# A change to a kernel

A Trainium2 kernel in raw Bass. Each change is traced through the code before it is run; then its result is given, and at the end why.

## The inputs

From the reference program:

~~~python
kernel_name = 'mk_seq_postln_d1_jaxref_r4_b59cee'
_drawn_inputs = setup_inputs
def setup_inputs(seed: int=0):
    np.random.seed(seed)
    _w = jnp.asarray
    def _L0_attn_setup():
        import jax, jax.numpy as jnp
        import numpy as np
        IN_FEATURES = 512
        HEAD_NUM = 64
        D = IN_FEATURES // HEAD_NUM
        SCALE = float(np.sqrt(D))
        key = jax.random.key(seed)
        ks = jax.random.split(key, 9)
        F = IN_FEATURES
        x = jax.random.normal(ks[0], (4, 256, F), dtype=jnp.float32)
        w = lambda k: jax.random.normal(k, (F, F), dtype=jnp.float32) * 0.02
        b = lambda k: jax.random.normal(k, (F,), dtype=jnp.float32) * 0.01
        return {'x': x, 'Wq': w(ks[1]), 'bq': b(ks[2]), 'Wk': w(ks[3]), 'bk': b(ks[4]), 'Wv': w(ks[5]), 'bv': b(ks[6]), 'Wo': w(ks[7]), 'bo': b(ks[8])}
    _L0_attn_in = _L0_attn_setup()
    def _L0_ffn_setup():
        import jax, jax.numpy as jnp
        import numpy as np
        TOPK = 6
        CAP = 256
        ROUTE_SCALE = 1.0
        key = jax.random.key(seed)
        k = jax.random.split(key, 6)
        B, T, C = (2, 512, 512)
        E, H, HS = (64, 64, 128)
        std = 0.01
        return {'x': jax.random.normal(k[0], (B, T, C), jnp.float32), 'w_gate': jax.random.normal(k[1], (C, E), jnp.float32) * std, 'w_shared_up': jax.random.normal(k[2], (C, 2 * HS), jnp.float32) * std, 'w_shared_down': jax.random.normal(k[3], (HS, C), jnp.float32) * std, 'w_up': jax.random.normal(k[4], (E, C, 2 * H), jnp.float32) * std, 'w_down': jax.random.normal(k[5], (E, H, C), jnp.float32) * std}
    _L0_ffn_in = _L0_ffn_setup()
    _d = {'L0_attn_x': _L0_attn_in['x'], 'L0_attn_Wq': _L0_attn_in['Wq'], 'L0_attn_bq': _L0_attn_in['bq'], 'L0_attn_Wk': _L0_attn_in['Wk'], 'L0_attn_bk': _L0_attn_in['bk'], 'L0_attn_Wv': _L0_attn_in['Wv'], 'L0_attn_bv': _L0_attn_in['bv'], 'L0_attn_Wo': _L0_attn_in['Wo'], 'L0_attn_bo': _L0_attn_in['bo'], 'L0_ffn_w_gate': _L0_ffn_in['w_gate'], 'L0_ffn_w_shared_up': _L0_ffn_in['w_shared_up'], 'L0_ffn_w_shared_down': _L0_ffn_in['w_shared_down'], 'L0_ffn_w_up': _L0_ffn_in['w_up'], 'L0_ffn_w_down': _L0_ffn_in['w_down']}
    _x0 = _d['L0_attn_x']
    _d['L0_attn_x'] = jax.random.normal(jax.random.fold_in(jax.random.key(seed), 1), (1, 2048, 512), dtype=_x0.dtype)
    del _x0
    return _d
def setup_inputs(seed=0):
    import zlib
    import numpy as np
    out = dict(_drawn_inputs(seed))
    spreads = {}
    factors = {'L0_attn_Wq': 8.0,
     'L0_attn_bq': 8.0,
     'L0_attn_Wk': 8.0,
     'L0_attn_bk': 8.0,
     'L0_attn_Wv': 7.693,
     'L0_attn_bv': 8.0,
     'L0_attn_Wo': 6.288,
     'L0_attn_bo': 5.907,
     'L0_ffn_w_gate': 8.0,
     'L0_ffn_w_shared_up': 8.0,
     'L0_ffn_w_shared_down': 8.0,
     'L0_ffn_w_up': 8.0,
     'L0_ffn_w_down': 8.0}
    for name, (base, spread) in spreads.items():
        noise = np.random.default_rng([zlib.crc32(name.encode()), seed]).standard_normal(out[name].shape)
        drawn = base * np.exp(spread * noise) if base else spread * noise
        out[name] = jnp.asarray(drawn.astype(out[name].dtype))
    for name, factor in factors.items():
        out[name] = (out[name] * factor).astype(out[name].dtype)
    return out
~~~

## The kernel

This version passes the check below. Parts that the changes do not touch are left out, as marked.

~~~python
from contextlib import ExitStack
from itertools import zip_longest
import numpy as np
import concourse.bass as bass
from concourse import mybir
F32 = mybir.dt.float32
F32R = mybir.dt.float32r
BF16 = mybir.dt.bfloat16
U32 = mybir.dt.uint32
ALU = mybir.AluOpType
ACT = mybir.ActivationFunctionType
AX = mybir.AxisListType
P = 128
BANK = 512
class Counter:
    def __init__(self, handle):
        self.handle, self.count = handle, 0
    def add(self, n):
        self.count += n
        return (self, self.count)
class Queue:
    def __init__(self):
        self.ops, self.seen = [], {}
    def wait(self, *marks):
        for mark in marks:
            if mark is None:
                continue
            counter, value = mark
            if self.seen.get(id(counter), 0) < value:
                self.seen[id(counter)] = value
                self.ops.append(lambda e, h=counter.handle, v=value: e.wait_ge(h, v))
    def do(self, op, counter=None, by=1):
        if counter is None:
            self.ops.append(op)
            return None
        self.ops.append(lambda e, h=counter.handle: op(e).then_inc(h, by))
        return counter.add(by)
    def run(self, e):
        for op in self.ops:
            op(e)
def build(nc, x, Wq, bq, Wk, bk, Wv, bv, Wo, bo, w_gate, w_sup, w_sdown, w_up, w_down, out):
    _, T, C = x.shape
    D = 64
    H = C // D
    SCALE = float(np.sqrt(8.0))
    E = w_gate.shape[1]
    HE = w_down.shape[1]
    HS = w_sdown.shape[0]
    TOPK, CAP, EPS = 6, 256, 1e-5
    KC = C // P
    NT = T // P
    QC = 256
    QT = QC // P
    NCH = T // QC
    HALF = T // 2
    KT4 = T // P // 4
    SKIP = 1 << 17
    ctx = ExitStack()
    with ctx:
        def sb(name, shape, dt=F32, stack=ctx):
            return stack.enter_context(nc.sbuf_tensor(name, shape, dt))
        def counter(name):
            return Counter(ctx.enter_context(nc.semaphore(name)))
        def hbm(name, shape, dt=F32):
            return nc.dram_tensor(name, shape, dt).ap()
# ... lines 66 to 69 left out
        slots = [ctx.enter_context(nc.psum_tensor(f"slot{i}", [P, 2 * BANK], F32)) for i in range(3)]
        pv_acc = ctx.enter_context(nc.psum_tensor("pv_acc", [P, BANK], F32))
        misc = ctx.enter_context(nc.psum_tensor("misc", [P, BANK], F32))
        slot_free = [[], [], []]
        slot_turn = [0]
        def take_slot():
            i = slot_turn[0] % 3
            slot_turn[0] += 1
            return i, slots[i]
        ident = sb("ident", [P, P])
        slot_of = sb("slot_of", [P, NT, TOPK], U32)
        weight_of = sb("weight_of", [P, NT, TOPK])
        half_neg = sb("half_neg", [P, 1])
        att = ExitStack()
        rows_first = ExitStack()
        stage = [sb(f"stage{i}", [P, 2, C], F32, rows_first) for i in range(4)]
        stage_gap = sb("stage_gap", [P, 4, T], F32, rows_first)
        stage += [sb(f"stage{i}", [P, 2, C], F32, rows_first) for i in range(4, NT // 2)]
        rows_first.close()
        k_stack = sb("k_stack", [P, H, T], F32R, att)
        early = ExitStack()
        raw_k = ExitStack()
        w_raw = [sb("w_raw0", [P, KC, C], F32, raw_k)]
        raw_k.close()
        q_hi = [sb("q_hi0", [P, 2 * BANK], F32R, early)]
        q_lo = [sb("q_lo0", [P, 2 * BANK], F32R, early)]
        w_raw += [sb(f"w_raw{i}", [P, KC, C], F32, early) for i in (1, 2)]
        q_hi.append(sb("q_hi1", [P, 2 * BANK], F32R, early))
        q_lo.append(sb("q_lo1", [P, 2 * BANK], F32R, early))
        x_lo = sb("x_lo", [P, NT, KC, P], F32R, early)
        early.close()
        v_pair = sb("v_pair", [P, NT, H, P], F32R, att)
        wo_sb = sb("wo_sb", [P, KC, C], F32, att)
        wg_sb = sb("wg_sb", [P, KC, E], F32, att)
        bo_all = sb("bo_all", [P, C], F32, att)
        before = sb("before", [P, P], BF16, att)
        ones_bf = sb("ones_bf", [P, P], BF16, att)
        iota_e = sb("iota_e", [P, E], F32, att)
        count_so_far = sb("count_so_far", [P, E], BF16, att)
        pro = ExitStack()
        x_hi = sb("x_hi", [P, NT, KC, P], F32R, pro)
        w_hi, w_lo = [None] * 2, [None] * 2
        w_hi[0], w_lo[0] = (sb(name, [P, KC, C], F32R, pro) for name in ("w_hi0", "w_lo0"))
        v_rows = ExitStack()
        bv_all = sb("bv_all", [P, C], F32, v_rows)
        v_gap = sb("v_gap", [P, C], F32, v_rows)
        v_plain = [sb(f"v_plain{i}", [P, 2, C], F32, v_rows) for i in range(2)]
        v_rows.close()
        w_hi[1], w_lo[1] = (sb(name, [P, KC, C], F32R, pro) for name in ("w_hi1", "w_lo1"))
        zeros = sb("zeros", [P, C // 2], F32, pro)
        bias_k = sb("bias_k", [P, KC], F32, pro)
        bias_q = sb("bias_q", [P, KC], F32, pro)
        pro.close()
        prob = sb("prob", [P, 2, QT, T], F32, att)
        p_hi = [sb(f"p_hi{i}", [P, 4, QC], F32R, att) for i in range(2)]
        p_lo = [sb(f"p_lo{i}", [P, 4, QC], F32R, att) for i in range(2)]
        q_stack = [sb(f"q_stack{i}", [P, 2, QC], F32R, att) for i in range(2)]
        row_min = sb("row_min", [P, 2, QT, 2], F32, att)
        row_sum = sb("row_sum", [P, 2, QT, 2], F32, att)
        row_inv = sb("row_inv", [P, QT], F32, att)
        scaled = sb("scaled", [P, QC], F32, att)
        moved = sb("moved", [P, QC], F32, att)
        feats = sb("feats", [P, H // 2, QC], F32, att)
        resid = [sb(f"resid{i}", [P, C], F32, att) for i in range(QT)]
        x1_t = sb("x1_t", [P, KC, P], F32, att)
        small = sb("small", [P, 40], F32, att)
        stats, top_sum, top_f = small[:, 0:6], small[:, 6:7], small[:, 7:13]
# ... lines 137 to 145 left out
        NB, NY = 5, 3
# ... lines 147 to 153 left out
        up_hi = [sb(f"up_hi{i}", [P, KC, 2 * HE], F32R) for i in range(2)]
        up_lo = [sb(f"up_lo{i}", [P, KC, 2 * HE], F32R) for i in range(2)]
        sup_hi = sb("sup_hi", [P, KC, 2 * HS], F32R)
        sup_lo = sb("sup_lo", [P, KC, 2 * HS], F32R)
        gate_e = [sb(f"gate_e{i}", [P, CAP]) for i in range(2)]
        gate_g = [sb(f"gate_g{i}", [P, CAP]) for i in range(2)]
        hid = [sb(f"hid{i}", [P, CAP]) for i in range(2)]
        y_out = [sb(f"y_out{i}", [P, 2, C]) for i in range(NY)]
        base = sb("base", [P, NT, C])
        NG, NF = 24, 4
        got = [sb(f"got{i}", [P, C]) for i in range(NG)]
        f_stats = sb("f_stats", [P, 2, 6])
        f_mv = sb("f_mv", [P, NT, 2])
        f_rstd = sb("f_rstd", [P, NT])
        final = [sb(f"final{i}", [P, C]) for i in range(NF)]
        pe, act, dve, pool, sp = Queue(), Queue(), Queue(), Queue(), Queue()
        c_pe = {n: counter(f"pe_{n}") for n in ("fill", "scores", "turned", "pv", "misc")}
        c_act = {n: counter(f"act_{n}") for n in ("hi", "exp", "misc")}
        c_dve = {n: counter(f"dve_{n}") for n in ("min", "lo", "chain")}
        c_pool = {n: counter(f"pool_{n}") for n in ("const", "chain", "lo")}
        d = {n: counter(f"dma_{n}") for n in (
            "wk", "wq", "wv", "bias", "bv", "once", "zero", "qst0", "qst1", "moved", "feats", "resid0", "resid1", "sup", "x0", "x1", "x2", "x3", "x4", "x5", "x6", "x7",
            "q0", "q1", "st", "r0", "r1", "r2", "r3", "r4", "y0", "y1", "y2", "o0", "o1", "o2", "o3")}
        d_got = [counter(f"dma_got{i}") for i in range(NG)]
        def chain(op):
            dve.wait((c_dve["chain"], c_dve["chain"].count))
            return dve.do(op, c_dve["chain"])
        def pool_chain(op):
            pool.wait((c_pool["chain"], c_pool["chain"].count))
            return pool.do(op, c_pool["chain"])
        def bank_product(dst, pairs, start=True, stop=True):
            for n, (a, b) in enumerate(pairs[:-1]):
                pe.do(lambda e, a=a, b=b, n=n: e.matmul(dst, a, b, start=start and n == 0, stop=False))
            a, b = pairs[-1]
            return lambda e: e.matmul(dst, a, b, start=start and len(pairs) == 1, stop=stop)
        pool.do(lambda e: e.memset(ident[:, :], 0.0), c_pool["const"])
        pool.wait((c_pool["const"], 1))
        ident_ready = pool.do(lambda e: e.affine_select(
            out=ident[:, :], in_=ident[:, :], compare_op=ALU.not_equal, fill=1.0, base=0,
            pattern=[[-1, P]], channel_multiplier=1), c_pool["const"])
        zeros_ready = pool.do(lambda e: e.memset(zeros[:, :], 0.0), c_pool["const"])
        pool.do(lambda e: e.memset(half_neg[:, :], -0.5))
        pool.do(lambda e: e.memset(count_so_far[:, :], 0.0))
        pool.do(lambda e: e.iota(iota_e[:, :], [[1, E]], base=0, channel_multiplier=0,
                                 allow_small_or_imprecise_dtypes=True))
        ones_ready = pool.do(lambda e: e.memset(ones_bf[:, :], 1.0), c_pool["const"])
        pool.wait(ones_ready)
        consts = pool.do(lambda e: e.affine_select(
            out=before[:, :], in_=ones_bf[:, :], compare_op=ALU.is_gt, fill=0.0, base=0,
            pattern=[[1, P]], channel_multiplier=-1), c_pool["const"])
        def w_view(w):
            return w.rearrange("(k p) n -> p k n", p=P)
        x_rows = x.rearrange("b (g t p) n -> (b g) p t n", t=2, p=P)
        def load_x(groups):
            return [sp.do(lambda e, g=g: e.dma_start(stage[g][:, :, :], x_rows[g]), d[f"x{g}"], 16) for g in groups]
        x_landed = load_x(range(2))
        wk_in = sp.do(lambda e: e.dma_start(w_raw[0][:, :, :], w_view(Wk)), d["wk"], 16)
        x_landed += load_x(range(2, NT // 2))
        for b, t in ((bk, bias_k), (bq, bias_q)):
            bias_in = sp.do(lambda e, b=b, t=t: e.dma_start(t[:, :], b), d["bias"], 16)
        wq_in = sp.do(lambda e: e.dma_start(w_raw[1][:, :, :], w_view(Wq)), d["wq"], 16)
        wv_in = sp.do(lambda e: e.dma_start(w_raw[2][:, :, :], w_view(Wv)), d["wv"], 16)
        def split_weights(i, landed, *free):
            act.wait(landed, *free)
            rounded = act.do(lambda e: e.activation(w_hi[i % 2][:, :, :], w_raw[i][:, :, :], ACT.Copy), c_act["hi"])
            dve.wait(rounded)
            return dve.do(lambda e: e.tensor_tensor(
                w_lo[i % 2][:, :, :], w_raw[i][:, :, :], w_hi[i % 2][:, :, :].bitcast(F32), ALU.subtract), c_dve["lo"])
        w_split, x_split = [], []
        def turn_x(g):
            i, slot = take_slot()
            view = slot[:, :].rearrange("p (t k q) -> p t k q", t=2, k=KC)
            pe.wait(ident_ready, x_landed[g], *slot_free[i])
            for t in range(2):
                for k in range(KC):
                    last = (lambda e, g=g, t=t, k=k, view=view: e.transpose(
                        view[:, t, k, :], stage[g][:, t, k * P:(k + 1) * P], ident[:, :]))
                    if (t, k) == (1, KC - 1):
                        x_read = pe.do(last, c_pe["fill"])
                    else:
                        pe.do(last)
            act.wait(x_read)
            tiles = slice(2 * g, 2 * g + 2)
            rounded = act.do(lambda e, view=view, tiles=tiles: e.activation(x_hi[:, tiles, :, :], view, ACT.Copy), c_act["hi"])
            dve.wait(rounded)
            x_split.append(dve.do(lambda e, view=view, tiles=tiles: e.tensor_tensor(
                x_lo[:, tiles, :, :], view, x_hi[:, tiles, :, :].bitcast(F32), ALU.subtract), c_dve["lo"]))
            slot_free[i] = [x_split[-1]]
        turn_x(0)
# ... lines 243 to 246 left out
        sp.wait(zeros_ready)
        zero_row = zeros[:, :].unsqueeze(1).to_broadcast([P, 4, C // 2])
        disp_pieces = disp_hbm.rearrange("(g p t) (u n) -> g p (t u) n", p=P, t=2, u=2)
        zero_pieces = [lambda e, g=g: e.dma_start(disp_pieces[g], zero_row) for g in range(E * CAP // (P * 2))]
        def zero_some(count):
            for _ in range(count):
                if zero_pieces:
                    sp.do(zero_pieces.pop(0), d["zero"], 16)
        q_stored = [None] * 2
        def three_products(a, b):
            return [(a[0], b[0]), (a[0], b[1]), (a[1], b[0])]
        for n_w, (name, bias) in enumerate((("k", bias_k), ("q", bias_q))):
            halves = range(T // (2 * BANK))
            for g, pair in ([(g, pair) for g in halves for pair in range(H // 2)] if name == "k" else
                            [(g, pair) for pair in range(H // 2) for g in halves]):
                if len(x_split) < NT // 2:
# ... lines 263 to 273 left out
                if name == "k":
                    zero_some(4)
                    for odd in range(2):
                        h, hi, lo = 2 * pair + odd, slice(odd * D, (odd + 1) * D), slice((1 - odd) * D, (2 - odd) * D)
                        act.wait(made, bias_in)
                        rounded = act.do(lambda e, h=h, hi=hi, slot=slot, tok=tok, bias=bias, pair=pair: e.activation(
                            k_stack[hi, h, tok], slot[hi, :], ACT.Identity, bias=bias[hi, pair:pair + 1]), c_act["hi"])
                        dve.wait(rounded)
                        slot_free[i] = [dve.do(lambda e, h=h, hi=hi, lo=lo, slot=slot, tok=tok, bias=bias, pair=pair:
                                              e.scalar_tensor_tensor(
                            out=k_stack[lo, h, tok], in0=slot[hi, :], scalar=bias[hi, pair:pair + 1],
                            in1=k_stack[hi, h, tok].bitcast(F32), op0=ALU.add, op1=ALU.subtract), c_dve["lo"])]
                else:
                    zero_some(2)
                    qh, ql = q_hi[g % 2], q_lo[g % 2]
                    act.wait(made, bias_in, q_stored[g % 2])
                    rounded = act.do(lambda e, slot=slot, bias=bias, pair=pair, qh=qh: e.activation(
                        qh[:, :], slot[:, :], ACT.Identity, bias=bias[:, pair:pair + 1]), c_act["hi"])
                    dve.wait(rounded)
                    slot_free[i] = [dve.do(lambda e, slot=slot, bias=bias, pair=pair, qh=qh, ql=ql: e.scalar_tensor_tensor(
                        out=ql[:, :], in0=slot[:, :], scalar=bias[:, pair:pair + 1],
                        in1=qh[:, :].bitcast(F32), op0=ALU.add, op1=ALU.subtract), c_dve["lo"])]
                    sp.wait(*slot_free[i])
                    for part, src in ((0, qh), (1, ql)):
                        q_stored[g % 2] = sp.do(lambda e, src=src, part=part, pair=pair, tok=tok: e.dma_start(
                            q_hbm[pair, part, :, tok], src[:, :].bitcast(F32)), d[f"qst{g % 2}"], 16)
                if (name, g, pair) == ("k", 1, 0):
                    w_split.append(split_weights(1, wq_in))
            if name == "k":
                w_split.append(split_weights(2, wv_in, made))
                for a, b in ((wo_sb[:, :, :], w_view(Wo)), (wg_sb[:, :, :], w_view(w_gate)),
                             (bo_all[:, :], bo.partition_broadcast(P))):
                    once_in = sp.do(lambda e, a=a, b=b: e.dma_start(a, b), d["once"], 16)
        sp.wait(made)
        bv_in = sp.do(lambda e: e.dma_start(bv_all[:, :], bv.partition_broadcast(P)), d["bv"], 16)
        v_split = [[], []]
        for g in range(NT // 2):
            zero_some(2)
            i, slot = take_slot()
            pe.wait(w_split[2], *slot_free[i])
            for t in range(2):
                last = bank_product(slot[:, t * BANK:(t + 1) * BANK], [ab for k in range(KC) for ab in three_products(
                    [xt[:, 2 * g + t, k, :] for xt in (x_hi, x_lo)], [w[0][:, k, :] for w in (w_hi, w_lo)])])
                made = pe.do(last, c_pe["fill"])
            vp = v_plain[g % 2]
            dve.wait(made, bv_in, *v_split[g % 2])
            added = dve.do(lambda e, slot=slot, vp=vp: e.tensor_tensor(
                vp[:, :, :], slot[:, :].rearrange("p (t n) -> p t n", t=2),
                bv_all[:, :].unsqueeze(1).to_broadcast([P, 2, C]), ALU.add), c_dve["chain"])
            slot_free[i] = [added]
            act.wait(added)
            for t in range(2):
                src = vp[:, t, :].rearrange("p (h c) -> p h c", h=H)
                rounded = act.do(lambda e, g=g, t=t, src=src: e.activation(
                    v_pair[:, 2 * g + t, :, 0:D], src, ACT.Copy), c_act["hi"])
            pool.wait(rounded)
            dve.wait(rounded)
            for t in range(2):
                src = vp[:, t, :].rearrange("p (h c) -> p h c", h=H)
                op = (lambda e, g=g, t=t, src=src: e.tensor_tensor(
                    v_pair[:, 2 * g + t, :, D:P], src, v_pair[:, 2 * g + t, :, 0:D].bitcast(F32), ALU.subtract))
                v_split[g % 2].append(dve.do(op, c_dve["lo"]) if t else pool_chain(op))
        def barrier():
            marks = [(c, c.count) for c in (*c_pe.values(), *c_act.values(), *c_dve.values(), *c_pool.values(),
                                            *d.values()) if c.count]
            for q in (pe, act, dve, pool, sp):
                q.wait(*marks)
        groups = [(c, h) for c in range(NCH) for h in range(H)]
        q_in, q_read = {}, [None] * 2
        lowest, exp_done, t_read, hi_done, lo_done, pv_read = {}, {}, {}, {}, {}, [None] * 2
        copy_read = {}
        misc_free = [None]
        pv_free = [None]
        def load_q(m):
            c, h = groups[m]
            sp.wait(q_read[m % 2])
            src = q_hbm[h // 2, :, (h % 2) * D:(h % 2 + 1) * D, c * QC:(c + 1) * QC].rearrange("s c q -> c s q")
            for half in (slice(0, D), slice(D, P)):
                q_in[m] = sp.do(lambda e, half=half: e.dma_start(q_stack[m % 2][half, :, :].bitcast(F32), src),
                                d[f"q{m % 2}"], 16)
        def scores(m, u):
# ... lines 355 to 359 left out
            for n in range(2):
                pe.wait(*slot_free[i][:n + 1])
                for part in range(2):
# ... lines 363 to 366 left out
                    if (n, part) == (1, 1):
                        made = pe.do(op, c_pe["scores"])
                    else:
                        pe.do(op)
            q_read[m % 2] = made
            return i, slot, made
        def keep_scores(m, u, i, slot, made):
            half, j = divmod(u, QT)
            dve.wait(made, t_read.get((m - 2, half)), copy_read.get((m - 2, half)))
            first = 3.0e38 if half == 0 else row_min[:, m % 2, j, 0:1]
            if half:
                dve.wait((c_dve["min"], c_dve["min"].count))
            low = dve.do(lambda e: e.tensor_scalar(
                prob[:, m % 2, j, half * HALF:(half + 1) * HALF], slot[:, :], -1.0 / SCALE, first, ALU.mult, ALU.min,
                accum_out=row_min[:, m % 2, j, half:half + 1]), c_dve["min"])
            slot_free[i] = [low]
            lowest[m, j] = low
        def raise_exp(m, u):
            half, j = divmod(u, QT)
            act.wait(lowest[m, j])
            exp_done[m, j, half] = act.do(lambda e: e.activation(
                prob[:, m % 2, j, half * HALF:(half + 1) * HALF], prob[:, m % 2, j, half * HALF:(half + 1) * HALF],
                ACT.Exp, bias=row_min[:, m % 2, j, 1:2], scale=-1.0,
                accum_out=row_sum[:, m % 2, j, half:half + 1]), c_act["exp"])
        def turn(m, u):
# ... lines 392 to 418 left out
        def split_lo(u, i, view):
            b = u % 2
            for half in range(2 - u % 2):
                dve.wait(hi_done[b, half])
                two = slice(2 * half, 2 * half + 2)
                lo_done[b, half] = dve.do(lambda e, two=two: e.tensor_tensor(
                    p_lo[b][:, two, :], view[:, two, :], p_hi[b][:, two, :].bitcast(F32), ALU.subtract), c_dve["lo"])
            slot_free[i] = [lo_done[b, 0], slot_free[i][0] if u % 2 else lo_done[b, 1]]
        def times_v(m, u):
            c, h = groups[m]
# ... lines 429 to 431 left out
            for t in range(4):
                pe.wait(hi_done[b, t // 2], lo_done[b, t // 2])
                for part, src in enumerate((p_hi[b], p_lo[b])):
# ... lines 435 to 438 left out
                    if (t, part) == (3, 1):
                        pv_read[b] = pe.do(op, c_pe["pv"])
                    else:
                        pe.do(op)
        inv_done = {}
        inverted = {}
        def invert_sums(m):
            dve.wait(*(exp_done[m, j, 1] for j in range(QT)))
            chain(lambda e: e.tensor_tensor(row_inv[:, :], row_sum[:, m % 2, :, 0], row_sum[:, m % 2, :, 1], ALU.add))
            inverted[m] = chain(lambda e: e.reciprocal(row_inv[:, :], row_inv[:, :]))
        def spread_inverse(m):
            pe.wait(inverted[m], misc_free[0])
            for j in range(QT):
                made = pe.do(lambda e, j=j: e.transpose(
                    misc[:, j * P:(j + 1) * P], row_inv[:, j:j + 1].to_broadcast([P, P]), ident[:, :]), c_pe["misc"])
            act.wait(made, feats_done.get(m - 1))
            inv_done[m] = act.do(lambda e: e.activation(scaled[:, :], misc[:, 0:QC], ACT.Copy), c_act["misc"])
            misc_free[0] = inv_done[m]
        feats_read, feats_done, moved_done = [None], {}, [None]
        def finish_group(m):
            dve.wait(inv_done[m], pv_read[1], moved_done[0])
            pv_free[0] = done = dve.do(lambda e: e.tensor_tensor(
                scaled[:, :], pv_acc[:, 0:QC], scaled[:, :], ALU.mult), c_dve["chain"])
            sp.wait(done)
            return done, sp.do(lambda e: e.dma_start(moved[0:D, :], scaled[D:P, :]), d["moved"], 16)
        def join_halves(m, done, lo_in):
            pair, odd = divmod(groups[m][1], 2)
            target = moved[0:D, :] if odd else feats[0:D, pair, :]
            pool.wait(done, lo_in, feats_read[0])
            moved_done[0] = feats_done[m] = pool_chain(lambda e: e.tensor_tensor(
                target, scaled[0:D, :], moved[0:D, :], ALU.add))
            if odd:
                sp.wait(feats_done[m])
                moved_done[0] = feats_done[m] = sp.do(lambda e: e.dma_start(
                    feats[D:P, pair, :], target), d["feats"], 16)
        x_tiles = x.rearrange("b (t p) n -> (b t) p n", p=P)
        x1_stored, scattered, counted = [None], [None], [None]
        scat_counters = [counter("dma_scat")]
        resid_free = [[]] * QT
        resid_in, biased = {}, {}
        def load_resid(c, j):
            sp.wait(*resid_free[j])
            resid_in[j] = sp.do(lambda e: e.dma_start(resid[j][:, :], x_tiles[c * QT + j]), d[f"resid{j}"], 16)
        def bias_resid(j):
            pool.wait(resid_in[j])
            biased[j] = pool_chain(lambda e: e.tensor_tensor(resid[j][:, :], resid[j][:, :], bo_all[:, :], ALU.add))
        def chunk_end(c):
            def steps(count):
                yield from [None] * (2 * count)
            def project(j):
                pe.wait(feats_done[c * H + H - 1], feats_done[c * H + H - 2], misc_free[0])
                made = pe.do(bank_product(misc[:, :], [
                    (feats[:, k, j * P:(j + 1) * P], wo_sb[:, k, :]) for k in range(KC)]), c_pe["misc"])
                feats_read[0] = made
                return made
            def add_resid(j, made):
                dve.wait(made, biased[j])
                misc_free[0] = chain(lambda e: e.tensor_tensor(resid[j][:, :], misc[:, :], resid[j][:, :], ALU.add))
            def measure(j):
                chain(lambda e: e.bn_stats(stats[:, :], resid[j][:, :]))
                chain(lambda e: e.bn_aggr(mean_var[j][:, :], stats[:, :]))
                return chain(lambda e: e.tensor_scalar(mean_var[j][:, 1:2], mean_var[j][:, 1:2], EPS, None, ALU.add))
            def root(j, var):
                pool.wait(var)
                return pool_chain(lambda e: e.tensor_tensor(rstd[j][:, :], mean_var[j][:, 1:2], half_neg[:, :], ALU.pow))
            def dispatch(t, j, rooted):
                dve.wait(rooted)
                x1 = resid[j]
                normed = chain(lambda e: e.tensor_scalar(
                    x1[:, :], x1[:, :], mean_var[j][:, 0:1], rstd[j][:, 0:1], ALU.subtract, ALU.mult))
                sp.wait(normed)
                stored = x1_stored[0] = sp.do(lambda e: e.dma_start(x1_hbm[t * P:(t + 1) * P, :], x1[:, :]), d["st"], 16)
                yield
                pe.wait(normed, misc_free[0])
                for k in range(KC):
                    made = pe.do(lambda e, k=k: e.transpose(
                        misc[:, k * P:(k + 1) * P], x1[:, k * P:(k + 1) * P], ident[:, :]), c_pe["misc"])
                yield
                act.wait(made, (c_dve["chain"], c_dve["chain"].count))
                misc_free[0] = flipped = act.do(lambda e: e.activation(
                    x1_t[:, :, :], misc[:, :].rearrange("p (k q) -> p k q", k=KC), ACT.Copy), c_act["misc"])
                yield
                pe.wait(flipped, misc_free[0])
                gated = made = pe.do(bank_product(misc[:, 0:E], [(x1_t[:, k, :], wg_sb[:, k, :]) for k in range(KC)]),
                                     c_pe["misc"])
                yield
                act.wait(made, (c_dve["chain"], c_dve["chain"].count))
                misc_free[0] = raised = act.do(lambda e: e.activation(score[:, :], misc[:, 0:E], ACT.Exp, scale=-1.0),
                                               c_act["misc"])
                yield from steps(1)
                dve.wait(raised)
                chain(lambda e: e.tensor_scalar(score[:, :], score[:, :], 1.0, None, ALU.add))
                chain(lambda e: e.reciprocal(score[:, :], score[:, :]))
                yield from steps(1)
# ... lines 533 to 537 left out
                chain(lambda e: e.tensor_tensor(
                    onehot[:, :, :], iota_e[:, :].unsqueeze(1).to_broadcast([P, TOPK, E]),
                    top_f[:, :].unsqueeze(2).to_broadcast([P, TOPK, E]), ALU.is_equal))
                yield from steps(1)
                dve.wait(counted[0])
                mask = chain(lambda e: e.tensor_reduce(
                    picked[:, :], onehot[:, :, :].rearrange("p k e -> p e k"), AX.X, ALU.max))
                yield from steps(1)
                chain(lambda e: e.tensor_reduce(top_sum[:, :], top[:, 0:TOPK], AX.X, ALU.add))
                chain(lambda e: e.reciprocal(top_sum[:, :], top_sum[:, :]))
                yield from steps(1)
                chain(lambda e: e.tensor_scalar(top[:, 0:TOPK], top[:, 0:TOPK], top_sum[:, 0:1], None, ALU.mult))
                yield
                pe.wait(mask, misc_free[0], counted[0])
                made = pe.do(bank_product(misc[:, 0:E], [
                    (before[:, :], picked[:, :]), (ones_bf[:, :], count_so_far[:, :])]), c_pe["misc"])
                yield
                pool.wait(made, mask)
                counted[0] = pool_chain(lambda e: e.tensor_tensor(
                    count_so_far[:, :], count_so_far[:, :], picked[:, :], ALU.add))
                dve.wait(made)
                misc_free[0] = chain(lambda e: e.tensor_tensor(
                    onehot[:, :, :], onehot[:, :, :], misc[:, 0:E].unsqueeze(1).to_broadcast([P, TOPK, E]), ALU.mult))
                yield from steps(1)
                dve.wait(scattered[0])
                chain(lambda e: e.tensor_reduce(place[:, :], onehot[:, :, :], AX.X, ALU.add))
                yield from steps(1)
                chain(lambda e: e.tensor_scalar(over[:, :], place[:, :], float(CAP), float(SKIP), ALU.is_ge, ALU.mult))
                chain(lambda e: e.scalar_tensor_tensor(out=slot_f[:, :], in0=top_f[:, :], scalar=float(CAP),
                                                       in1=place[:, :], op0=ALU.mult, op1=ALU.add))
                to_go = chain(lambda e: e.tensor_tensor(scat[:, :], slot_f[:, :], over[:, :], ALU.add))
                yield
                yield "x1_t is free"
                pool.wait(to_go, normed, (d["zero"], d["zero"].count))
                for k in range(TOPK):
                    scattered[0] = pool.do(lambda e, k=k: e.indirect_dma_start(
                        disp_hbm, bass.IndirectOffsetOnAxis(scat[:, k:k + 1], 0), x1[:, :], None,
                        bounds_check=E * CAP - 1, oob_is_err=False), scat_counters[0], 16)
                    if k == 3:
                        chain(lambda e: e.tensor_scalar(over[:, :], place[:, :], float(CAP - 1), None, ALU.min))
                        chain(lambda e: e.scalar_tensor_tensor(
                            out=slot_of[:, t, :], in0=top_f[:, :], scalar=float(CAP), in1=over[:, :],
                            op0=ALU.mult, op1=ALU.add))
                    if k == TOPK - 1:
                        chain(lambda e: e.scalar_tensor_tensor(
# ... lines 583 to 595 left out
            made = project(1)
            yield
            add_resid(1, made)
            rooted = root(0, var)
            yield from steps(1)
            var = measure(1)
            yield from steps(1)
            first = dispatch(c * QT, 0, rooted)
            for said in first:
                yield
                if said:
                    break
                if var:
                    rooted, var = root(1, var), None
            for _ in zip_longest(first, dispatch(c * QT + 1, 1, rooted)):
                yield
        side_work = []
        def side_step():
            for work in side_work[:]:
                if next(work, "over") == "over":
                    side_work.remove(work)
        sp.wait(added, (d["qst0"], d["qst0"].count), (d["qst1"], d["qst1"].count))
        load_q(0)
        load_q(1)
        barrier()
        pe.wait(once_in)
        pool.wait(once_in)
        STEPS, LAG = 4, 6
        later = []
        last = len(groups) * STEPS
        for s in range(last + LAG + 2):
            m, u = divmod(s - LAG, STEPS)
            mv, uv = divmod(s - LAG - 1, STEPS)
            if 0 <= s - LAG < last:
                turned_quad = turn(m, u)
            if s < last:
                made_scores = scores(s // STEPS, s % STEPS)
                if s % STEPS == STEPS - 1 and s // STEPS + 2 < len(groups):
                    load_q(s // STEPS + 2)
            side_step()
            if 0 <= s - LAG < last:
                split_lo(u, *turned_quad)
            if LAG < s <= last + LAG:
                times_v(mv, uv)
                if uv == STEPS - 1:
                    later.append((s + 1, lambda mv=mv, halves=finish_group(mv): join_halves(mv, *halves)))
                    chunk, head = groups[mv]
                    if head == H - 2:
# ... lines 644 to 659 left out
        for q in (act, dve, pool, sp):
            q.wait((c_pe["scores"], c_pe["scores"].count), (c_pe["pv"], c_pe["pv"].count))
        sup_in = None
        for a, b in ((sup_w[:, :, :], w_view(w_sup)), (sdown_w[:, :], w_sdown)):
            sup_in = sp.do(lambda e, a=a, b=b: e.dma_start(a, b), d["sup"], 16)
        act.wait(sup_in)
        rounded = act.do(lambda e: e.activation(sup_hi[:, :, :], sup_w[:, :, :], ACT.Copy), c_act["hi"])
        dve.wait(rounded)
        sup_split = dve.do(lambda e: e.tensor_tensor(
            sup_lo[:, :, :], sup_w[:, :, :], sup_hi[:, :, :].bitcast(F32), ALU.subtract), c_dve["lo"])
        x1_rows = x1_hbm.rearrange("(g t p) n -> g p t n", t=2, p=P)
        disp_rows = disp_hbm.rearrange("(g t p) n -> g p t n", t=2, p=P)
        y_rows = y_hbm.rearrange("(g t p) n -> g p t n", t=2, p=P)
        items = [("shared", g) for g in range(NT // 2)] + [("expert", e) for e in range(E)]
        rows_in, rows_done, turned_in, up_split, up_done, hid_done, down_done = {}, {}, {}, {}, {}, {}, {}
        y_stored = [None] * NY
        up_bank, up_free = [pv_acc, misc], [pv_free[0], None]
        def load_rows(n):
            kind, g = items[n]
            b = n % NB
            if n >= NB:
                sp.wait(*rows_done[n - NB])
            src = x1_rows if kind == "shared" else disp_rows
            if kind == "expert":
                sp.do(lambda e: e.dma_start(up_w[b][:, :, :], w_up[g].rearrange("(k p) n -> p k n", p=P)), d[f"r{b}"], 16)
                sp.do(lambda e: e.dma_start(down_w[b][:, :], w_down[g]), d[f"r{b}"], 16)
                sp.wait(scattered[0])
            else:
                sp.wait(x1_stored[0])
            rows_in[n] = sp.do(lambda e: e.dma_start(rows[b][:, :, :], src[g]), d[f"r{b}"], 16)
        def flip_rows(n):
# ... lines 691 to 694 left out
            for k in range(KC):
                for t in range(2):
                    made = (lambda e, k=k, t=t: e.transpose(view[:, k, t, :], rows[b][:, t, k * P:(k + 1) * P], ident[:, :]))
                    if (k, t) == (KC - 1, 1):
                        made = pe.do(made, c_pe["turned"])
                    else:
                        pe.do(made)
            rows_done[n] = [made]
# ... lines 703 to 777 left out
        N = len(items)
        AHEAD, SIDE = NB - 1, 4
        CLEAR = NCH - 1
        def beside(count):
            for _ in range(count):
                side_step()
        loaded = 0
        for n in range(-2, N):
# ... lines 786 to 804 left out
            beside(SIDE)
        pool.wait(*((d[f"y{b}"], d[f"y{b}"].count) for b in range(NY)))
        pool.wait(*((c, c.count) for c in (*c_pe.values(), *c_act.values(), *c_dve.values(), *c_pool.values())))
        got_free, got_in = [None] * NG, {}
        out_tiles = out.rearrange("b (t p) n -> (b t) p n", p=P)
        def gather(t):
            for k in range(TOPK):
                for u in (t, t + 1):
                    g = (u * TOPK + k) % NG
                    pool.wait(got_free[g])
                    got_in[u, k] = pool.do(lambda e, g=g, k=k, u=u: e.indirect_dma_start(
                        got[g][:, :], None, y_hbm, bass.IndirectOffsetOnAxis(slot_of[:, u, k:k + 1], 0),
                        bounds_check=E * CAP - 1, oob_is_err=False), d_got[g], 16)
# ... lines 818 to 831 left out
        def take_root(t, var):
            pool.wait(var)
            return pool_chain(lambda e: e.tensor_tensor(
                f_rstd[:, t:t + 2], f_mv[:, t:t + 2, 1], half_neg[:, :].to_broadcast([P, 2]), ALU.pow))
        def store_normed(t, root):
            for u in (t, t + 1):
                b = u % NF
                dve.wait(root, (d[f"o{b}"], d[f"o{b}"].count))
                normed = dve.do(lambda e, u=u, b=b: e.tensor_scalar(
                    final[b][:, :], base[:, u, :], f_mv[:, u, 0:1], f_rstd[:, u:u + 1], ALU.subtract, ALU.mult),
                    c_dve["chain"])
                sp.wait(normed)
                sp.do(lambda e, u=u, b=b: e.dma_start(out_tiles[u], final[b][:, :]), d[f"o{b}"], 16)
# ... lines 845 to 854 left out
        store_normed(NT - 2, take_root(NT - 2, var))
        sp.wait(*((c, c.count) for c in (*d.values(), *d_got, *scat_counters)))
        block = ctx.enter_context(nc.Block())
        block.sync(sp.run)
# ... lines 859 to 862 left out
_INS = ["L0_attn_x", "L0_attn_Wq", "L0_attn_bq", "L0_attn_Wk", "L0_attn_bk", "L0_attn_Wv", "L0_attn_bv",
        "L0_attn_Wo", "L0_attn_bo", "L0_ffn_w_gate", "L0_ffn_w_shared_up", "L0_ffn_w_shared_down",
        "L0_ffn_w_up", "L0_ffn_w_down"]
_OUTS = [((1, 2048, 512), "float32")]
def kernel(**inputs):
# ... lines 868 to 871 left out
    for name in _INS:
# ... lines 873 to 877 left out
        args.append(nc.dram_tensor(f"in_{name}", a.shape, mybir.dt.from_np(a.dtype), kind="ExternalInput").ap())
    for i, (shape, dtype) in enumerate(_OUTS):
        dt = mybir.dt.from_np(np.dtype(dtype))
        args.append(nc.dram_tensor(f"out_{i}", shape, dt, kind="ExternalOutput").ap())
# ... lines 882 to 885 left out
~~~

## The check

Each version is built for the chip and then run in the instruction-level simulator with its race detector on. The run must end, and the outputs must be finite and agree with the reference within bounds. A version can fail by a data race, a semaphore race, a deadlock, NaN or inf, wrong values, a read of memory that it has not written, or a refusal by the build. The simulator fills memory that was never written with NaN and refuses most reads of bytes that still belong to an earlier tile.

## Change 1, to the kernel above

~~~diff
--- before.py
+++ after.py
@@ -88,12 +88,12 @@
         rows_first.close()
         k_stack = sb("k_stack", [P, H, T], F32R, att)
         early = ExitStack()
+        w_raw = [None] + [sb(f"w_raw{i}", [P, KC, C], F32, early) for i in (1, 2)]
         raw_k = ExitStack()
-        w_raw = [sb("w_raw0", [P, KC, C], F32, raw_k)]
+        w_raw[0] = sb("w_raw0", [P, KC, C], F32, raw_k)
         raw_k.close()
         q_hi = [sb("q_hi0", [P, 2 * BANK], F32R, early)]
         q_lo = [sb("q_lo0", [P, 2 * BANK], F32R, early)]
-        w_raw += [sb(f"w_raw{i}", [P, KC, C], F32, early) for i in (1, 2)]
         q_hi.append(sb("q_hi1", [P, 2 * BANK], F32R, early))
         q_lo.append(sb("q_lo1", [P, 2 * BANK], F32R, early))
         x_lo = sb("x_lo", [P, NT, KC, P], F32R, early)
@@ -111,8 +111,7 @@
         w_hi, w_lo = [None] * 2, [None] * 2
         w_hi[0], w_lo[0] = (sb(name, [P, KC, C], F32R, pro) for name in ("w_hi0", "w_lo0"))
         v_rows = ExitStack()
-        bv_all = sb("bv_all", [P, C], F32, v_rows)
-        v_gap = sb("v_gap", [P, C], F32, v_rows)
+        v_gap = sb("v_gap", [P, 2, C], F32, v_rows)
         v_plain = [sb(f"v_plain{i}", [P, 2, C], F32, v_rows) for i in range(2)]
         v_rows.close()
         w_hi[1], w_lo[1] = (sb(name, [P, KC, C], F32R, pro) for name in ("w_hi1", "w_lo1"))
@@ -172,7 +171,7 @@
         c_dve = {n: counter(f"dve_{n}") for n in ("min", "lo", "chain")}
         c_pool = {n: counter(f"pool_{n}") for n in ("const", "chain", "lo")}
         d = {n: counter(f"dma_{n}") for n in (
-            "wk", "wq", "wv", "bias", "bv", "once", "zero", "qst0", "qst1", "moved", "feats", "resid0", "resid1", "sup", "x0", "x1", "x2", "x3", "x4", "x5", "x6", "x7",
+            "wk", "wq", "wv", "bias", "bv", "wo", "once", "zero", "qst0", "qst1", "moved", "feats", "resid0", "resid1", "sup", "x0", "x1", "x2", "x3", "x4", "x5", "x6", "x7",
             "q0", "q1", "st", "r0", "r1", "r2", "r3", "r4", "y0", "y1", "y2", "o0", "o1", "o2", "o3")}
         d_got = [counter(f"dma_got{i}") for i in range(NG)]
         def chain(op):
@@ -212,6 +211,8 @@
         for b, t in ((bk, bias_k), (bq, bias_q)):
             bias_in = sp.do(lambda e, b=b, t=t: e.dma_start(t[:, :], b), d["bias"], 16)
         wq_in = sp.do(lambda e: e.dma_start(w_raw[1][:, :, :], w_view(Wq)), d["wq"], 16)
+        bv_all = wo_sb[:, 0, :]
+        bv_in = sp.do(lambda e: e.dma_start(bv_all, bv.partition_broadcast(P)), d["bv"], 16)
         wv_in = sp.do(lambda e: e.dma_start(w_raw[2][:, :, :], w_view(Wv)), d["wv"], 16)
         def split_weights(i, landed, *free):
             act.wait(landed, *free)
@@ -301,11 +302,9 @@
                     w_split.append(split_weights(1, wq_in))
             if name == "k":
                 w_split.append(split_weights(2, wv_in, made))
-                for a, b in ((wo_sb[:, :, :], w_view(Wo)), (wg_sb[:, :, :], w_view(w_gate)),
+                for a, b in ((wg_sb[:, :, :], w_view(w_gate)),
                              (bo_all[:, :], bo.partition_broadcast(P))):
-                    once_in = sp.do(lambda e, a=a, b=b: e.dma_start(a, b), d["once"], 16)
-        sp.wait(made)
-        bv_in = sp.do(lambda e: e.dma_start(bv_all[:, :], bv.partition_broadcast(P)), d["bv"], 16)
+                    sp.do(lambda e, a=a, b=b: e.dma_start(a, b), d["once"], 16)
         v_split = [[], []]
         for g in range(NT // 2):
             zero_some(2)
@@ -319,9 +318,9 @@
             dve.wait(made, bv_in, *v_split[g % 2])
             added = dve.do(lambda e, slot=slot, vp=vp: e.tensor_tensor(
                 vp[:, :, :], slot[:, :].rearrange("p (t n) -> p t n", t=2),
-                bv_all[:, :].unsqueeze(1).to_broadcast([P, 2, C]), ALU.add), c_dve["chain"])
+                bv_all.unsqueeze(1).to_broadcast([P, 2, C]), ALU.add), c_dve["chain"])
             slot_free[i] = [added]
-            act.wait(added)
+            act.wait(added, *(q_stored if g == 2 else ()))
             for t in range(2):
                 src = vp[:, t, :].rearrange("p (h c) -> p h c", h=H)
                 rounded = act.do(lambda e, g=g, t=t, src=src: e.activation(
@@ -486,7 +485,7 @@
             def steps(count):
                 yield from [None] * (2 * count)
             def project(j):
-                pe.wait(feats_done[c * H + H - 1], feats_done[c * H + H - 2], misc_free[0])
+                pe.wait(wo_in, feats_done[c * H + H - 1], feats_done[c * H + H - 2], misc_free[0])
                 made = pe.do(bank_product(misc[:, :], [
                     (feats[:, k, j * P:(j + 1) * P], wo_sb[:, k, :]) for k in range(KC)]), c_pe["misc"])
                 feats_read[0] = made
@@ -614,12 +613,11 @@
             for work in side_work[:]:
                 if next(work, "over") == "over":
                     side_work.remove(work)
-        sp.wait(added, (d["qst0"], d["qst0"].count), (d["qst1"], d["qst1"].count))
+        sp.wait((d["qst0"], d["qst0"].count), (d["qst1"], d["qst1"].count))
         load_q(0)
         load_q(1)
         barrier()
-        pe.wait(once_in)
-        pool.wait(once_in)
+        wo_in = sp.do(lambda e: e.dma_start(wo_sb[:, :, :], w_view(Wo)), d["wo"], 16)
         STEPS, LAG = 4, 6
         later = []
         last = len(groups) * STEPS
~~~

### Trace

1. The diff, hunk by hunk.
- SBUF order: `w_raw1`, `w_raw2` move ahead of `w_raw0`/`q_hi0`/`q_lo0`.
- `bv_all` loses its tensor. `v_gap` grows from [P, C] to [P, 2, C].
- New semaphore `dma_wo`.
- `bv_all = wo_sb[:, 0, :]`. Its DMA moves to the start, between the wq and wv loads.
- Wo leaves the "once" group. `once_in`, `sp.wait(made)` and the late bv load go.
- The DVE add reads the new `bv_all`. ACT waits on `q_stored` at g == 2.
- `project` waits on `wo_in`.
- `added` leaves the SP wait before `load_q(0)`. `once_in` waits on PE and Pool go. Wo is loaded after `barrier()`.

2. Addresses per partition, with K = 1024 bytes and offset 0 at `k_stack`. `k_stack` is 8·2048·4 = 64K. Old early region: `w_raw0`, with `q_hi0`/`q_lo0` over it, 64–72K; `w_raw1` 72–80K; `w_raw2` 80–88K. New: `w_raw1` 64–72K, `w_raw2` 72–80K, `w_raw0` 80–88K with `q_hi0` 80–84K and `q_lo0` 84–88K over it. `q_hi1` 88–92K, `q_lo1` 92–96K and `x_lo` 96–128K are unmoved. The closes remain last-in, first-out: `raw_k` holds only the top tensor when closed. No total changes.

3. `v_pair` is 16·8·128·4 = 64K at 64–128K, 4K per tile, so trip g writes 8K at 64K + 8K·g. g=0 lies on `w_raw1`, g=1 on `w_raw2`, g=2 on `q_hi0`/`q_lo0`, g=3 on `q_hi1`/`q_lo1`, and g=4..7 on `x_lo`.

4. Could g=0 or g=1 overwrite raw weights still being read? The readers are ACT and DVE in `split_weights(1, wq_in)` and `split_weights(2, wv_in, made)`. The V products follow `pe.wait(w_split[2], ...)`, DVE follows `dve.wait(made, ...)`, and ACT writes after `act.wait(added, ...)`. The DVE subtraction for index 2 comes after that for index 1, and its mark lies at the head of this chain. The DMAs that filled both buffers were waited on by ACT as `landed`. Both trips are ordered.

5. Could g=2 or g=3 overwrite q halves that a store still reads? In the q phase, pair runs 0..3 and g 0,1, with two stores each, so qst0 and qst1 end at 4·2·16 = 128. `q_stored[0]` and `q_stored[1]` hold the marks of the last `part` store, both at 128. At g == 2 ACT executes `act.wait(added, *(q_stored ...))` before writing tiles 4 and 5. Reaching 128 needs every increment of every store, so no partial count can satisfy it. The Trainium skill on DMA states that only the full increment means the data has landed. Pool and DVE write the D:P halves after `rounded`, hence after ACT's wait. g=3 follows on the same ACT queue. Both buffers are covered by an explicit wait.

6. `q_hi0`/`q_lo0` over `w_raw0`: the readers of `w_raw0` are split 0's ACT and DVE instructions. The products that use that split precede the q products on PE, and ACT writes `q_hi0` after `act.wait(made, bias_in, ...)`. The waits before those k products are partly left out (lines 263–273), but the diff does not alter them or the relation of these two buffers.

7. `x_lo`: g=4 writes 96–104K, which is `x_lo` tiles 0–3, read by the V products of g=0,1. g=7 writes 120–128K, which is tiles 12–15, and the last two of those are read by g=7's own product, completed before `added`. Addresses there are unchanged.

8. The new home of bv. `wo_sb` begins at 128K, the end of `v_pair`, beyond `x_lo`. No early or stage tensor reaches it, so the early DMA hits no live data. It writes 2K, [P, 512], and signals bv = 16. The reader is the DVE add after `dve.wait(made, bv_in, ...)`. The operand is `bv_all.unsqueeze(1).to_broadcast([P, 2, C])` on an access pattern of 512 contiguous elements, starting at partition 0. The other input is PSUM, so there is one PSUM tensor input and one from SBUF, as before. The name is bound once, before the closures run.

9. Does Wo overwrite bv too soon, or arrive too late? The wo DMA is queued on SP after `barrier()`. That barrier makes SP wait on every counter with a nonzero count, including dve chain, which `added` increments for g=7, and bv = 16. Both the read and the earlier write are therefore ordered before it. `wo` has count 0 at that moment and is skipped, so no queue waits on it early. The only printed reader is `project`, with `pe.wait(wo_in, ...)`, needing 16 of a single 16-increment DMA. `wo_in` is assigned before the main loop runs any generator body.

10. Removed waits on `once_in`: the group now holds two DMAs, `wg_sb` and `bo_all`, count 32. `d["once"]` is in `d.values()`, so `barrier()` puts 32 on all five queues. PE reads `wg_sb` and Pool reads `bo_all` only afterwards.

11. Removed `sp.wait(made)`: it protected `bv_all` where that lay on `w_hi1`, and bv no longer lies there. SP's next work is zero pieces, which read `zeros`. Does another write need it? `v_plain0` and `v_plain1` lie over `w_hi1`/`w_lo1`, but DVE waits for a V product, and the Trainium skill says matmuls complete in program order, so the q products are finished.

12. Removed `added` before `load_q(0)`. Count from `x_hi`: 32K, then `w_hi0`/`w_lo0` to 48K, then `v_gap` 48–52K, `v_plain` 52–60K. Later tensors: `prob` 32K, `p_hi`/`p_lo` 16K, `q_stack0` and `q_stack1` 48–52K. Formerly `q_stack0` lay on `bv_all`, which needed `added`; now both lie on the unused `v_gap`. What remains beneath is the first half of `w_hi1`, read by DVE in split 1 and by the q products. SP waits for qst0 and qst1 at 128; each store was queued after `sp.wait(*slot_free[i])`, which follows DVE, ACT and the q product. That also orders the `q_hbm` writes before its reads. Could `q_stack` touch `v_plain`, still live? It ends at 52K, where `v_plain0` begins.

13. The barrier and zero pieces: 8·4 + 8·2 + 8·2 = 64 = 64·256/256, all issued before the barrier, so `zeros` can be reused afterwards.

14. Hang check: before `barrier()`, SP's printed waits only became fewer. ACT's new wait needs stores that depend on q-phase work already queued ahead of g=2. No cycle forms. The semaphores total 77, of the 256 on the core, of which some are reserved.

15. `chunk_end`, `scores`, `turn` and `times_v` are partly left out; another use of `once_in` or `wo_sb` there cannot be seen, and no printed line shows one.

16. Weighing: the riskiest new access is the V write at g=2,3 over the q halves, closed by the `q_stored` wait at g == 2. Next is the early `load_q`, closed by the 4K `v_gap` and the qst waits. Third is Wo over bv, closed by the barrier. No fault was found; the forecast is that the version passes.

Verdict before the run: it passes the check (chance of passing: 92 in 100).

### Result

The version passed the check.

## Why change 1 passed

A near version failed with a data race:

~~~text
RaceCondition: Single-core race (core 0)
WRITE(v_pair) without proper synchronization with prior op READ(q_hi0) that updates dma_qst0 to 112, but this WRITE only waited on dma_qst0 >= 96. The prior op is SDMA packets on HWDGE queue of SP (qSPDynamicHW) engines 0,1,2,3,4,5,6,7,8,9,10,11,12,13,14,15 (#74 on engine 0).
Prior Instruction I-134 :  SP DMACopy wait:S[dve_lo]>=34 out=[dt.float32@q_hbm_set+1572864:[[2048, 128], [1, 1024]]] in=[dt.float32@q_hi0_set:[[1024, 128], [1, 1024]]] queue=qSPDynamicHW mode=Copy oob_is_err=True cce_op=AluOpType.bypass single_packet=False ant_dge_precooked=True  update:S[dma_qst0]+=16
[cut]
~~~

From that version to this one (the hunks that bear on the fault; 4 others are left out):

~~~diff
--- before.py
+++ after.py
@@ -89,10 +89,10 @@
         k_stack = sb("k_stack", [P, H, T], F32R, att)
         early = ExitStack()
+        w_raw = [None] + [sb(f"w_raw{i}", [P, KC, C], F32, early) for i in (1, 2)]
         raw_k = ExitStack()
-        w_raw = [sb("w_raw0", [P, KC, C], F32, raw_k)]
+        w_raw[0] = sb("w_raw0", [P, KC, C], F32, raw_k)
         raw_k.close()
         q_hi = [sb("q_hi0", [P, 2 * BANK], F32R, early)]
         q_lo = [sb("q_lo0", [P, 2 * BANK], F32R, early)]
-        w_raw += [sb(f"w_raw{i}", [P, KC, C], F32, early) for i in (1, 2)]
         q_hi.append(sb("q_hi1", [P, 2 * BANK], F32R, early))
         q_lo.append(sb("q_lo1", [P, 2 * BANK], F32R, early))
@@ -321,5 +321,5 @@
                 bv_all.unsqueeze(1).to_broadcast([P, 2, C]), ALU.add), c_dve["chain"])
             slot_free[i] = [added]
-            act.wait(added)
+            act.wait(added, *(q_stored if g == 2 else ()))
             for t in range(2):
                 src = vp[:, t, :].rearrange("p (h c) -> p h c", h=H)
~~~

The tightest place is the V phase writing `v_pair` over the q halves while their stores to `q_hbm` may still read them. Trip g writes 8K at 64K + 8K·g. Here `q_hi0`/`q_lo0` sit at 80–88K (g = 2) and `q_hi1`/`q_lo1` at 88–96K (g = 3). `act.wait(added, *(q_stored if g == 2 else ()))` asks for 128 on both store semaphores before those writes. DVE and Pool write their halves after `rounded`.

The near version had `q_hi0`/`q_lo0` at 64–72K, under g = 0, and a bare `act.wait(added)`. The named read is that of a store to `q_hbm` from element 1572864 = 3·524288, pair 3's `q_hi0` store, which raises `dma_qst0` to 112. The writer had seen only 96, the mark needed before refilling `q_hi0` for pair 3.

In the starting kernel the same overlap was likely covered by `bv_in`. That load was queued on SP behind the stores, and DVE awaited it. The Trainium skill's DMA page says a later descriptor's completion on one engine's queue means earlier ones have finished reading. Loading bv early removes that cover.

The message faults the overwriter for a wait of only 96 where the read's own store brings `dma_qst0` to 112; the new ACT wait for 128 covers that increment. Relocation alone, without the ACT wait, is not run.

On a chip. No chip run of this version is shown, and a pass in the simulator leaves that open.

The trace in hindsight. The forecast was right. Step 5 decided it: 4·2·16 = 128 on each store semaphore, with ACT waiting for both at g == 2. Steps 2 and 3 put the q halves under g = 2 and g = 3. Step 11 is incomplete: it lists what `sp.wait(made)` protected but not that the late bv load, queued behind the q stores, had likely covered the `q_hi0` overlap. Step 6 leaned in part on left-out lines, and step 15 on the absence of a printed use. The result settles, for the simulator, the doubts about `load_q` under `v_plain`, Wo over bv, and hidden uses of `once_in`.

To carry over. When a DMA load is moved earlier on its queue, check whether its completion wait also covered earlier stores' reads of bytes that are later overwritten. If it did, the overwriting engine needs another wait that covers those reads, such as one for those stores' full count, directly or through another engine.
